# A change to a kernel

A Trainium2 kernel in raw Bass. Each change is traced through the code before it is run; then its result is given, and at the end why.

## The inputs

The reference program's inputs, by name, type and shape:

~~~text
L0_attn_x: float32 [8, 256, 128]
L0_attn_mask: int32 [4, 128]
L0_attn_Wq: float32 [128, 128]
L0_attn_bq: float32 [128]
L0_attn_Wk: float32 [128, 128]
L0_attn_bk: float32 [128]
L0_attn_Wv: float32 [128, 128]
L0_attn_bv: float32 [128]
L0_attn_Wo: float32 [128, 128]
L0_attn_bo: float32 [128]
L0_attn_embK: float32 [129, 8]
L0_attn_embV: float32 [129, 8]
L0_ffn_ln_gamma: float32 [128]
L0_ffn_ln_beta: float32 [128]
L0_ffn_Wr: float32 [8, 128]
L0_ffn_W12: float32 [8, 1024, 128]
L0_ffn_W3: float32 [8, 128, 512]
L0_c: float32 [8, 128]
L0_wmod: float32 [128, 768]
L1_attn_Wq: float32 [128, 128]
L1_attn_Wk: float32 [128, 128]
L1_attn_Wv: float32 [128, 128]
L1_ffn_w_gate: float32 [352, 128]
L1_ffn_w_up: float32 [352, 128]
L1_ffn_w_down: float32 [128, 352]
L1_c: float32 [8, 128]
L1_wmod: float32 [128, 768]
~~~

## The kernel

This version passes the check below. Parts that the changes do not touch are left out, as marked.

~~~python
from contextlib import ExitStack
import concourse.bass as bass
from concourse import mybir
F32 = mybir.dt.float32
BF16 = mybir.dt.bfloat16
I32 = mybir.dt.int32
U32 = mybir.dt.uint32
ALU = mybir.AluOpType
ACT = mybir.ActivationFunctionType
AX = mybir.AxisListType
P = 128
B, S = 8, 256
NT = B * S // P
TB = S // P
NH, DH = 16, 8
HG = NH // 2
QB = P // HG
NJ = S // QB
MRP = 64
UNITS = 16
# ... lines 21 to 27 left out
QBLK = 16
GA0, CB0, SB0, GB0, GA1, CB1, SB1, GB1 = range(8)
class Chain:
    def __init__(self, eng, sem, per=0, turn=0):
        self.eng, self.sem, self.per, self.at, self.turn = eng, sem, per, 0, turn
    def step(self, ins):
        self.at += 1
        ins.then_inc(self.sem, 1)
    def join(self, behind=0):
        self.eng.wait_ge(self.sem, self.turn * self.per + self.at - behind)
    def link(self, ins):
        self.step(ins)
        self.join()
    def end(self):
        assert self.at == self.per, (self.at, self.per)
# ... lines 43 to 53 left out
def program(nc, t, out):
    with ExitStack() as ctx:
        def sb(name, shape, dt=F32):
            return ctx.enter_context(nc.sbuf_tensor(name, shape, dt))
# ... lines 58 to 73 left out
        banks = [ctx.enter_context(nc.psum_tensor(f"bank{i}", [P, 512], F32)) for i in range(8)]
# ... lines 75 to 80 left out
def setup(nc, t, mem, banks):
    with ExitStack() as ctx:
        def sb(name, shape, dt=F32):
            return ctx.enter_context(nc.sbuf_tensor(name, shape, dt))
        def sem(name):
            return ctx.enter_context(nc.semaphore(name))
# ... lines 87 to 171 left out
def attention_rel(nc, t, mem, banks):
    with ExitStack() as ctx:
        def sb(name, shape, dt=F32):
            return ctx.enter_context(nc.sbuf_tensor(name, shape, dt))
        def sem(name):
            return ctx.enter_context(nc.semaphore(name))
# ... lines 178 to 198 left out
        negmax = sb("negmax", [P, 4, 2])
        probs = sb("probs", [P, 4, 2, S])
        sums = sb("sums", [P, 2, 2, NJ])
        inv = sb("inv", [P, 2, NJ])
# ... lines 203 to 214 left out
        S_bank, PT_bank, O_bank = banks[0:2], banks[2], banks[3:5]
        A_bank, C_bank, R_bank = banks[5], banks[6], banks[7]
# ... lines 217 to 223 left out
        a_full, a_free = sem("a_full"), sem("a_free")
# ... lines 225 to 229 left out
        scores_done, max_done, exp_done = sem("scores_done"), sem("max_done"), sem("exp_done")
        turned, pT_ready, pv_done = sem("turned"), sem("pT_ready"), sem("pv_done")
# ... lines 232 to 244 left out
        def _(sp):
# ... lines 246 to 261 left out
            def place_queries(b, par, s):
# ... lines 263 to 267 left out
                for q in range(QB):
                    sp.dma_start(Qr[q * DH:(q + 1) * DH, s, :, q, :], src[q, :, s, :, :]).then_inc(qr_in[s], 16)
            def gather_outputs(b, par):
# ... lines 271 to 276 left out
                for j in range(NJ):
                    c, at = j // HG, (j % HG) * QB
# ... lines 279 to 281 left out
            def batch(b, par, first, last):
# ... lines 283 to 285 left out
                if not last:
# ... lines 287 to 292 left out
            gather_outputs(B - 1, 1)
        @block.tensor
        def _(pe):
            def project(b, k):
                pe.wait_ge(a_free, 3 * b + k + 1)
                if k == 0:
                    pe.wait_ge(xn_ready, b + 1)
                    for c in range(TB):
                        mm = pe.transpose(A_bank[:, c * P:(c + 1) * P], xn[:, c, :], ident[:])
                elif k == 1:
                    pe.wait_ge(ht_ready, b + 1)
                    pe.matmul(A_bank[:, 0:S], W["WqT"][:], HT[:], start=True, stop=True)
                    mm = pe.matmul(A_bank[:, S:2 * S], W["WkT"][:], HT[:], start=True, stop=True)
                else:
                    for c in range(TB):
                        h = HT[:, c * P:(c + 1) * P]
                        pe.matmul(A_bank[:, c * P:(c + 1) * P], h, W["WvT"][:], start=True, stop=True)
                        q = A_bank[:, S + c * P:S + (c + 1) * P]
# ... lines 311 to 313 left out
            def scores(b, par, u):
# ... lines 315 to 319 left out
                pe.wait_ge(exp_done, b * UNITS + u + 1)
                for jj in range(2):
# ... lines 322 to 324 left out
                    at = jj * S
                    pe.matmul(S_bank[u % 2][:, at:at + S], Qc[:, s, j, :, :].rearrange("p q h -> p (q h)"),
                              keys[:, par, g, :], start=True, stop=False)
                    mm = pe.matmul(S_bank[u % 2][:, at + lo:at + hi], Qr[:, s, j, :, :].rearrange("p q h -> p (q h)"),
                                   EK[:, 240 - QB * j + lo:240 - QB * j + hi], start=False, stop=True)
                mm.then_inc(scores_done, 1)
            def turn(b, u):
                pe.wait_ge(exp_done, b * UNITS + u + 3)
                pe.wait_ge(pT_ready, b * UNITS + u + 2)
                for jj in range(2):
                    for c in range(2):
                        n = 2 * jj + c
                        mm = pe.transpose(PT_bank[:, n * P:(n + 1) * P], probs[:, u % 4, jj, c * P:(c + 1) * P], ident[:])
                mm.then_inc(turned, 1)
            def mix(b, u):
# ... lines 340 to 344 left out
                for jj in range(2):
                    j = 2 * jp + jj
                    for c in range(2):
                        mm = pe.matmul(O_bank[u % 2][:, jj * 192:(jj + 1) * 192], pT[:, u % 2, jj, c, :],
                                       VR[:, s, c, j, :], start=(c == 0), stop=(c == 1))
                mm.then_inc(pv_done, 1)
# ... lines 351 to 376 left out
            def batch(b, par, first, last):
                for k in range(UNITS + (3 if last else 0)):
# ... lines 379 to 384 left out
                    if not last and k in PROJECT_AT:
                        project(b + 1, PROJECT_AT.index(k))
                    if not first and k in FINISH_AT:
                        finish(b - 1, FINISH_AT.index(k))
                    if not first and k in ROUTE_AT:
                        route(b - 1, ROUTE_AT.index(k))
# ... lines 391 to 394 left out
            for k in range(2):
                finish(B - 1, k)
            for k in range(4):
                route(B - 1, k)
        @block.gpsimd
        def _(pool):
# ... lines 401 to 403 left out
            def far_keys(b, par):
                pool.wait_ge(k_ready, b + 1)
                for g in range(4):
# ... lines 407 to 409 left out
                    ins = pool.tensor_tensor(keys[:, par, g, cols], keys[:, par, g, cols], edge.broadcast_to([P, n]), ALU.add)
                ins.then_inc(keys_ready, 1)
            def spread_queries(b, s):
                pool.wait_ge(q_ready, b + 1)
                if not isinstance(b, int) or b:
                    pool.wait_ge(scores_done, UNITS * b - 8 + 8 * s)
                pool.tensor_tensor(Qc[:, s, :, :, :].rearrange("p j q h -> p (j q) h"),
                                   qT[:].unsqueeze(2).broadcast_to([P, S, HG]),
                                   head_mask[:, s, :].unsqueeze(1).broadcast_to([P, S, HG]), ALU.mult).then_inc(qc_ready, 1)
            def spread_values(b, par, s):
                pool.wait_ge(v_ready, b + 1)
                if not isinstance(b, int) or b:
                    pool.wait_ge(pv_done, b * UNITS - 8 + 8 * s + 2)
                pool.sem_inc(vr_wait, 1)
                for c in range(2):
                    pool.tensor_copy(VR[:, s, c, :, 0:64],
                                     V[:, par, c, 64 * s:64 * s + 64].unsqueeze(1).broadcast_to([P, NJ, 64])
                                     ).then_inc(vr_ready, 1)
            def batch(b, par, first, last):
                if not last:
# ... lines 430 to 433 left out
                if not last:
# ... lines 435 to 439 left out
                if not last:
# ... lines 441 to 446 left out
            for c in range(2):
                for j in range(NJ):
                    pool.dma_start(VR[:, 0, c, j, 64:64 + P], bass.AP(rv.tensor, (15 + 8 * c - j) * P, [[DH, P], [1, P]])
# ... lines 450 to 460 left out
            power(r_var, 2 * (B - 1), rvar, rrstd, r_rstd)
            power(r_var, 2 * (B - 1) + 1, rvar, rrstd, r_rstd)
        @block.scalar
        def _(act):
            def project(b, par, k):
                act.wait_ge(a_full, 3 * b + k + 1)
                if k == 0:
                    act.activation(HT[:], A_bank[:, 0:S], ACT.Identity, bias=modT[:, 1, bass.ds(b, 1)],
                                   scale=modT[:, 0, bass.ds(b, 1)]).then_inc(ht_ready, 1)
                    act.wait_ge(ht_ready, b + 1)
                elif k == 1:
                    if not isinstance(b, int) or b:
                        act.wait_ge(qc_ready, 2 * b)
                    act.activation(qT[:], A_bank[:, 0:S], ACT.Identity, bias=bq[:]).then_inc(q_ready, 1)
                    act.activation(keys[:, par, :, :], A_bank[:, S:2 * S].unsqueeze(1).broadcast_to([P, 4, S]),
                                   ACT.Identity, bias=bk[:]).then_inc(k_ready, 1)
                    act.wait_ge(k_ready, b + 1)
                else:
                    if not isinstance(b, int) or b:
                        act.wait_ge(q_sent, 16 * b)
                    act.activation(q_tok[:], A_bank[:, S:2 * S].rearrange("p (c d) -> p c d", c=TB),
                                   ACT.Identity).then_inc(q_tok_ready, 1)
                    act.activation(V[:, par, :, :], A_bank[:, 0:S].rearrange("p (c d) -> p c d", c=TB),
                                   ACT.Identity).then_inc(v_ready, 1)
                    act.wait_ge(v_ready, b + 1)
                act.sem_inc(a_free, 1)
            def exponent(b, par, u):
# ... lines 488 to 492 left out
                for jj in range(2):
                    j = 2 * jp + jj
                    a = act.activation(probs[:, u % 4, jj, :], S_bank[u % 2][:, jj * S:(jj + 1) * S], ACT.Exp,
                                       bias=negmax[:, u % 4, jj:jj + 1], accum_out=sums[:, par, s, j:j + 1])
                a.then_inc(exp_done, 1)
            def copy_turned(b, u):
                act.wait_ge(turned, b * UNITS + u + 5)
                act.wait_ge(pv_done, b * UNITS + u + 1)
                act.activation(pT[:, u % 2, :, :, :], PT_bank[:].rearrange("p (j c n) -> p j c n", j=2, c=2),
# ... lines 502 to 508 left out
            def batch(b, par, first, last):
                for k in range(UNITS + (3 if last else 0)):
# ... lines 511 to 515 left out
                    if not last and k in PROJECT_AT:
                        project(b + 1, 1 - par, PROJECT_AT.index(k))
# ... lines 518 to 521 left out
            act.sem_inc(exp_done, 2)
            act.sem_inc(turned, 4)
            act.sem_inc(pT_ready, 2)
            act.sem_inc(pv_done, 2)
            act.sem_inc(a_free, 1)
# ... lines 527 to 531 left out
            finish(B - 1)
            route(B - 1)
        @block.vector
        def _(dve):
# ... lines 536 to 545 left out
            def norm_in(b):
                own = Chain(dve, ln_step, 5, b)
# ... lines 548 to 550 left out
            def norm_out(b):
                dve.wait_ge(ln_rstd, b + 1)
                for c in range(TB):
                    a = dve.tensor_scalar(xn[:, c, :], X[:, bass.ds(TB * b + c, 1), :].rearrange("p c d -> p (c d)"),
                                          mv[:, c, 0:1], rstd[:, c:c + 1], ALU.subtract, ALU.mult)
                a.then_inc(xn_ready, 1)
            def row_max(b, u):
                dve.wait_ge(scores_done, b * UNITS + u + 1)
                dve.tensor_reduce(negmax[:, u % 4, :], S_bank[u % 2][:].rearrange("p (j n) -> p j n", j=2),
                                  AX.X, ALU.max, negate=True).then_inc(max_done, 1)
            def diagonal(b, par, u):
                s, jp = u // 8, u % 8
                dve.wait_ge(pv_done, b * UNITS + u + 3)
                dve.tensor_tensor(
                    om[:, u % 2, :, :].rearrange("p j (g d) -> p j g d", d=DH),
                    O_bank[u % 2][:, 0:384].rearrange("p (j g d) -> p j g d", j=2, d=DH),
                    pick[:].unsqueeze(1).unsqueeze(3).broadcast_to([P, 2, HG + QB, DH]), ALU.mult).then_inc(masked, 1)
                dve.wait_ge(masked, b * UNITS + u + 3)
                dve.tensor_reduce(o8[:, par, s, 2 * jp:2 * jp + 2, :],
                                  om[:, u % 2, :, :].rearrange("p j (g d) -> p j d g", d=DH),
                                  AX.X, ALU.add).then_inc(summed, 1)
            def normalise(b, par, s):
                dve.wait_ge(exp_done, b * UNITS + 8 * s + 10)
                dve.reciprocal(inv[:, s, :], sums[:, par, s, :]).then_inc(inv_done, 1)
                dve.wait_ge(inv_done, 2 * b + s + 4)
                dve.wait_ge(summed, b * UNITS + 8 * s + 8)
                dve.tensor_tensor(o8[:, par, s, :, :], o8[:, par, s, :, :],
                                  inv[:, s, :].unsqueeze(2).broadcast_to([P, NJ, DH]), ALU.mult).then_inc(normed, 1)
            def finish(b):
                dve.wait_ge(y_full, b + 1)
                dve.tensor_tensor(gated[:], C_bank[:, 0:S].rearrange("p (c d) -> p c d", c=TB),
                                  G[:, GA0, bass.ds(b, 1), :].broadcast_to([P, TB, P]), ALU.mult).then_inc(y_gated, 1)
# ... lines 583 to 585 left out
            def route(b, k):
                own = Chain(dve, r_step, 17, b)
                own.at = (0, 5, 14, 17)[k]
                if k < 2:
# ... lines 590 to 593 left out
                    else:
                        dve.wait_ge(r_rstd, 2 * b + 1)
                        for c in range(TB):
                            own.step(dve.tensor_scalar(stage[:, c, :], X[:, bass.ds(TB * b + c, 1), :].rearrange("p c d -> p (c d)"),
                                                       rmv[:, c, 0:1], rrstd[:, c:c + 1], ALU.subtract, ALU.mult))
                        own.join()
                        for op, kind in ((ALU.mult, CB0), (ALU.add, SB0)):
                            own.link(dve.tensor_tensor(stage[:], stage[:], G[:, kind, bass.ds(b, 1), :].broadcast_to([P, TB, P]), op))
                        moments(own, stage, rstats, rmv, rvar)
                        dve.sem_inc(r_var, 1)
                elif k == 2:
                    dve.wait_ge(r_rstd, 2 * b + 2)
                    for c in range(TB):
                        a = dve.tensor_scalar(stage[:, c, :], stage[:, c, :], rmv[:, c, 0:1], rrstd[:, c:c + 1],
                                              ALU.subtract, ALU.mult)
                    own.link(a)
                    for op, row in ((ALU.mult, gamma), (ALU.add, beta)):
                        own.link(dve.tensor_tensor(stage[:], stage[:], row[:].unsqueeze(1).broadcast_to([P, TB, P]), op))
# ... lines 612 to 616 left out
            def batch(b, par, first, last):
                for k in range(UNITS + (4 if last else 0)):
# ... lines 619 to 627 left out
                    if not last and k == 0:
                        norm_in(b + 1)
                    if not last and k == 1:
# ... lines 631 to 633 left out
                    if not first and k in ROUTE_AT:
                        route(b - 1, ROUTE_AT.index(k))
# ... lines 636 to 639 left out
            norm_in(0)
# ... lines 641 to 643 left out
            finish(B - 1)
            for k in range(4):
                route(B - 1, k)
def route(nc, t, mem, banks):
    with ExitStack() as ctx:
        def sb(name, shape, dt=F32):
            return ctx.enter_context(nc.sbuf_tensor(name, shape, dt))
        def sem(name):
            return ctx.enter_context(nc.semaphore(name))
        XN = mem["XN"]
        order = sb("order", [P, E])
        before = sb("before", [P, P], BF16)
# ... lines 656 to 660 left out
        thin = {k: sb(f"route_{k}", [P, NT]) for k in ("max", "sum", "inv")}
# ... lines 662 to 674 left out
        def _(pe):
            pe.wait_ge(w_in, 4 * 16)
            pe.wait_ge(sel_ready, 1)
            pe.matmul(banks[2][:, 0:NT * E], before[:], sel[:].rearrange("p t e -> p (t e)"), start=True, stop=False)
            for i in range(NT - 1):
                mm = pe.matmul(banks[2][:, (i + 1) * E:NT * E].rearrange("p (t e) -> p t e", e=E), all_ones[:],
                               sel[:, i, :].unsqueeze(1).broadcast_to([P, NT - 1 - i, E]),
# ... lines 682 to 684 left out
        def _(act):
            act.wait_ge(shifted, 1)
            act.activation(wide["prob"][:], wide["rest"][:], ACT.Exp).then_inc(exped, 1)
# ... lines 688 to 697 left out
        def _(dve):
            dve.wait_ge(w_in, 4 * 16)
            own = Chain(dve, dve_step)
            over_e = lambda v: v.unsqueeze(2).broadcast_to([P, NT, E])
            over_t = lambda v: v.unsqueeze(1).broadcast_to([P, NT, E])
# ... lines 703 to 710 left out
            own.link(dve.reciprocal(thin["inv"][:], thin["sum"][:]))
            own.link(dve.tensor_tensor(w["prob"], w["prob"], over_e(thin["inv"][:]), ALU.mult))
            src = w["prob"]
            for k in range(2):
# ... lines 715 to 717 left out
                own.link(dve.tensor_tensor(w["key"], w["eq"], over_t(order[:]), ALU.mult))
                own.link(dve.tensor_reduce(key, w["key"], AX.X, ALU.max))
                own.link(dve.tensor_tensor(chosen, w["key"], over_e(key), ALU.is_equal))
                if k == 0:
                    own.link(dve.scalar_tensor_tensor(out=w["rest"], in0=chosen, scalar=-2.0, in1=src,
                                                      op0=ALU.mult, op1=ALU.add))
# ... lines 724 to 726 left out
            own.link(dve.tensor_copy(w["rank"], banks[2][:, 0:NT * E].rearrange("p (t e) -> p t e", e=E)))
            for k in range(2):
                own.link(dve.tensor_tensor(w["tmp"], w["rank"], w[f"sel{k + 1}"], ALU.mult))
# ... lines 730 to 732 left out
            own.link(dve.tensor_tensor(mem["share"][:], v["best"], v["kept"], ALU.mult))
            own.link(dve.tensor_scalar(v["base"], v["bestkey"], -float(CAP), float(E * CAP), ALU.mult, ALU.add))
# ... lines 735 to 739 left out
            own.link(dve.tensor_tensor(v["flat"], v["flat"], v["kept"], ALU.mult))
            own.link(dve.tensor_tensor(v["flat"], v["flat"], spare[:], ALU.add))
            dve.tensor_copy(to[:], v["flat"]).then_inc(slots_ready, 1)
def experts(nc, t, mem, banks):
    with ExitStack() as ctx:
        def sb(name, shape, dt=F32):
            return ctx.enter_context(nc.sbuf_tensor(name, shape, dt))
        def sem(name):
            return ctx.enter_context(nc.semaphore(name))
# ... lines 749 to 779 left out
        def _(pe):
            pe.sem_inc(up_done, 2)
            with pe.Fori(0, E // 2) as i:
                for p in range(2):
# ... lines 784 to 786 left out
                    for c in range(ET):
                        mm = pe.transpose(banks[c // 4][:, (c % 4) * P:(c % 4 + 1) * P], xe[:, p, c, :], ident[:])
                    mm.then_inc(turned, 1)
                    pe.wait_ge(xeT_ready, 2 * e + 4)
                    for u in range(U):
                        f, half = u // 2, u % 2
                        pe.wait_ge(h_ready, e * U + u + 1)
                        for n in range(2):
                            mm = pe.matmul(banks[2 + 2 * (u % 2) + n][:, 0:H], W12[:, p, n * FF + f * P:n * FF + (f + 1) * P],
# ... lines 796 to 799 left out
                    for c in range(ET):
                        for f in range(FC):
                            mm = pe.matmul(banks[6 + c // 4][:, (c % 4) * P:(c % 4 + 1) * P], hT[:, p, f, c * P:(c + 1) * P],
# ... lines 803 to 807 left out
        def _(act):
            with act.Fori(0, E // 2) as i:
                for p in range(2):
                    e = 2 * i + p
                    act.wait_ge(turned, e + 1)
                    for n in range(2):
                        act.activation(xeT[:, p, n * 512:min(CAP, n * 512 + 512)], banks[n][:, 0:min(512, CAP - n * 512)],
                                       ACT.Identity).then_inc(xeT_ready, 1)
                    for u in range(U):
                        act.wait_ge(gu_full, e * U + u + 1)
                        act.activation(silu[:, u % 2, :], banks[2 + 2 * (u % 2)][:, 0:H], ACT.Silu).then_inc(silu_done, 1)
# ... lines 819 to 824 left out
        def _(dve):
# ... lines 826 to 830 left out
            with dve.Fori(0, E // 2) as i:
                for p in range(2):
                    e = 2 * i + p
                    for u in range(U):
                        f, half = u // 2, u % 2
                        dve.wait_ge(silu_done, e * U + u + 1)
                        dve.tensor_tensor(hT[:, p, f, half * H:(half + 1) * H], silu[:, u % 2, :],
                                          banks[3 + 2 * (u % 2)][:, 0:H], ALU.mult).then_inc(h_ready, 1)
                    dve.wait_ge(y_full, e + 1)
                    dve.wait_ge(y_out[p], i * 16 + 16)
                    dve.tensor_copy(ye[:, p, 0:4, :], banks[6][:].rearrange("p (c d) -> p c d", c=4)).then_inc(xe_copy, 1)
                    dve.tensor_copy(ye[:, p, 4, :], banks[7][:, 0:P]).then_inc(y_ready, 1)
def fp4_round(dve, own, jobs):
    blocks = lambda v: v.rearrange("p (b k) -> p b k", k=QBLK)
    wide = lambda v, n: v.unsqueeze(2).broadcast_to([v.shape[0], n // QBLK, QBLK])
    def steps(x, q, amax, inv, size, low, n):
# ... lines 847 to 849 left out
        yield lambda: dve.tensor_scalar(amax, amax, 1.0 / 6.0, 1e-12, ALU.mult, ALU.max)
        yield lambda: dve.reciprocal(inv, amax)
        yield lambda: dve.tensor_tensor(blocks(size), blocks(size), wide(inv, n), ALU.mult)
# ... lines 853 to 855 left out
        yield lambda: dve.tensor_scalar(low, low, 0.5, None, ALU.mult)
        for mid in (2.5, 3.5):
            yield lambda mid=mid: passed(low, mid)
        yield lambda: dve.tensor_scalar(size, size, 5.0, 2.0, ALU.is_gt, ALU.mult)
# ... lines 860 to 862 left out
        yield lambda: dve.tensor_tensor(blocks(q), blocks(low), wide(amax, n), ALU.mult)
# ... lines 864 to 871 left out
def ffn_weights(nc, t, mem, banks):
    with ExitStack() as ctx:
        def sb(name, shape, dt=F32):
            return ctx.enter_context(nc.sbuf_tensor(name, shape, dt))
        def sem(name):
            return ctx.enter_context(nc.semaphore(name))
        ident, WgT, WuT, WdT = (mem[k] for k in ("ident", "WgT", "WuT", "WdT"))
        N = 6 * P + FI
        raw = sb("w_raw", [P, N])
        size, low = sb("w_size", [P, N]), sb("w_low", [P, N])
        amax, inv = sb("w_amax", [P, N // QBLK]), sb("w_inv", [P, N // QBLK])
# ... lines 883 to 887 left out
        def _(sp):
            sp.wait_ge(cleared, 1)
            for m, name in enumerate(("w_gate", "w_up")):
                w = t[name]
                at = 3 * m * P
                sp.dma_start(raw[:, at:at + 2 * P].rearrange("p (c k) -> p c k", c=2),
                             w[0:2 * P].rearrange("(c p) k -> p c k", p=P)).then_inc(w_in, 16)
                sp.dma_start(raw[0:FI - 2 * P, at + 2 * P:at + 3 * P], w[2 * P:FI]).then_inc(w_in, 16)
            sp.dma_start(raw[:, 6 * P:N], t["w_down"]).then_inc(w_in, 16)
        @block.vector
        def _(dve):
            dve.memset(raw[:], 0.0).then_inc(cleared, 1)
            own = Chain(dve, step)
            dve.wait_ge(w_in, 5 * 16)
            cuts = [(0, 3 * P), (3 * P, 6 * P), (6 * P, N)]
            for do in fp4_round(dve, own, [(raw[:, a:z], raw[:, a:z], amax[:, a // QBLK:z // QBLK], inv[:, a // QBLK:z // QBLK],
# ... lines 904 to 907 left out
            for m, dst in enumerate((WgT, WuT)):
                dve.wait_ge(full, m + 1)
                dve.tensor_copy(dst[:], banks[m][:, 0:FI]).then_inc(copied, 1)
            dve.wait_ge(full, 3)
            dve.tensor_copy(WdT[:, 0:2, :], banks[2][:, 0:2 * P].rearrange("p (c n) -> p c n", c=2)).then_inc(copied, 1)
            dve.tensor_copy(WdT[0:FI - 2 * P, 2, :], banks[2][0:FI - 2 * P, 2 * P:3 * P]).then_inc(copied, 1)
        @block.tensor
        def _(pe):
            pe.wait_ge(w_ready, 1)
            for m in range(2):
                for at, w in CH:
                    mm = pe.transpose(banks[m][:, at:at + w], raw[0:w, 3 * m * P + at:3 * m * P + at + P], ident[0:w, 0:w])
                mm.then_inc(full, 1)
            for at, w in CH:
                mm = pe.transpose(banks[2][0:w, at:at + P], raw[:, 6 * P + at:6 * P + at + w], ident[:])
            mm.then_inc(full, 1)
def attention_causal(nc, t, mem, banks, out):
    with ExitStack() as ctx:
        def sb(name, shape, dt=F32):
            return ctx.enter_context(nc.sbuf_tensor(name, shape, dt))
        def sem(name):
            return ctx.enter_context(nc.semaphore(name))
# ... lines 930 to 936 left out
        index = sb("index", [P, 2, 2, TB], U32)
# ... lines 938 to 945 left out
        Q9 = sb("Q9", [9 * DH, 2, NH, S], BF16)
        K9 = sb("K9", [9 * DH, 2, NH, S], BF16)
        negmax = sb("L1_negmax", [P, 4, TB])
        probs = sb("L1_probs", [P, 4, TB, S])
        sums, inv = sb("L1_sums", [P, 2, TB, NH]), sb("L1_inv", [P, TB, NH])
        pT = sb("L1_pT", [P, 4, 3, P])
        att = sb("L1_att", [P, TB, P])
        hn = sb("hn", [P, TB, P])
        fmv, fvar, frstd = sb("ffn_mv", [P, TB, 2]), sb("ffn_var", [P, TB]), sb("ffn_rstd", [P, TB])
        fstats = sb("ffn_stats", [P, TB, 6])
        hqT = sb("hqT", [P, TB, P])
        gate = sb("ffn_gate", [P, TB, FI])
        mid = sb("ffn_mid", [P, TB, FI])
        size, low = sb("ffn_size", [P, TB, FI]), sb("ffn_low", [P, TB, FI])
        amax, qinv = sb("ffn_amax", [P, TB, FI // QBLK]), sb("ffn_qinv", [P, TB, FI // QBLK])
# ... lines 961 to 968 stand in the diff
        SPLIT_AT = (4, 5)
        GATHER_AT = (7, 8)
        FFN_AT = (5, 6, 7, 13, 14)
        QUANT_IN, QUANT_MID = (2, 4), (9, 12)
        FJ = len(FFN_AT)
        w_in = sem("L1_w_in")
        gathered, index_ready = sem("y_gathered"), sem("index_ready")
        pool_seen = sem("L1_pool_seen")
        half_neg_ready = sem("L1_half_neg_ready")
        pre_step, seen = sem("L1_pre_step"), sem("L1_seen")
        var_ready, rstd_ready, xn_ready = sem("L1_var_ready"), sem("L1_rstd_ready"), sem("L1_xn_ready")
        a_full, a_free = sem("L1_a_full"), sem("L1_a_free")
        ht_ready, qk_copied, qk_ready, v_ready, split_step, parts_ready = (
            sem(n) for n in ("L1_ht_ready", "L1_qk_copied", "L1_qk_ready", "L1_v_ready", "L1_split_step", "L1_parts_ready"))
        parts_sent, qk_in, sp_seen = sem("L1_parts_sent"), sem("L1_qk_in"), sem("L1_sp_seen")
# ... lines 984 to 990 stand in the diff
        f_full, f_free = sem("f_full"), sem("f_free")
        res_ready = sem("res_ready")
        stored = [sem(f"stored{p}") for p in range(2)]
        block = ctx.enter_context(nc.Block())
        out_v = out.rearrange("(b c p) d -> b p c d", c=TB, p=P)
        parts_dram = nc.dram_tensor("qk_parts_dram", [3, 2, P, S], BF16)
        def unit(b, n):
            return (b, n) if n < UNITS else (b + 1, n - UNITS)
        def spaced(todo, between):
            todo = list(todo)
            steps = between[1] - between[0] + 1
            return [(between[0] + n * steps // len(todo), do) for n, do in enumerate(todo)]
        def every_period(eng, period):
            period(0, 0, True, False)
            with eng.Fori(0, B // 2 - 1) as i:
                period(2 * i + 1, 1, False, False, i)
                period(2 * i + 2, 0, False, False, i)
            period(B - 1, 1, False, True, B // 2 - 1)
        @block.sync
        def _(sp):
            def place_parts(b, par):
# ... lines 1012 to 1015 left out
                if not isinstance(b, int) or b:
                    sp.wait_ge(scores_done, UNITS * (b - 1) + 1)
                for i in range(3):
                    for j in range(3):
                        rows = slice((3 * i + j) * DH, (3 * i + j + 1) * DH)
                        for dst, n, w in ((Q9, i, 0), (K9, j, 1)):
                            sp.dma_start(dst[rows, par, :, :], parts_dram.ap()[n, w].rearrange("(h d) s -> d h s", d=DH)
                                         ).then_inc(qk_in, 16)
            def period(b, par, first, last, half=0):
                if not last:
# ... lines 1026 to 1028 left out
            def store(b, par):
                sp.wait_ge(res_ready, b + 1)
                dst = out_v[b] if isinstance(b, int) else out_v[bass.ds(b, 1)].rearrange("b p c d -> p (b c) d")
# ... lines 1032 to 1035 left out
                sp.sem_inc(stored[p], 16)
            place_parts(0, 0)
            every_period(sp, period)
            store(B - 1, 1)
            for p in range(2):
                sp.wait_ge(stored[p], 16 + 16 * (B // 2))
        @block.tensor
# ... lines 1043 to 1048 stand in the diff
                        mm = pe.transpose(A_bank[:, c * P:(c + 1) * P], xn[:, c, :], ident[:])
                elif k == 1:
                    pe.wait_ge(ht_ready, b + 1)
                    pe.matmul(A_bank[:, 0:S], Wq[:], HT[:], start=True, stop=True)
                    mm = pe.matmul(A_bank[:, S:2 * S], Wk[:], HT[:], start=True, stop=True)
                else:
                    for c in range(TB):
                        mm = pe.matmul(A_bank[:, c * P:(c + 1) * P], HT[:, c * P:(c + 1) * P], Wv[:], start=True, stop=True)
                mm.then_inc(a_full, 1)
            def scores(b, par, h):
                if h == 0:
# ... lines 1060 to 1070 stand in the diff
                mm.then_inc(turned, 1)
# ... lines 1072 to 1092 stand in the diff
                    pe.wait_ge(m_ready, b + 1)
                    for c in range(TB):
                        for at, w in CH:
                            mm = pe.transpose(F_bank[c][0:w, at:at + P], mid[:, c, at:at + w], ident[:])
                else:
                    for c in range(TB):
                        for n, (at, w) in enumerate(CH):
                            mm = pe.matmul(F_bank[0][:, c * P:(c + 1) * P], mT[0:w, c, n, :], WdT[0:w, n, :],
                                           start=(n == 0), stop=(n == 2))
                mm.then_inc(f_full, 1)
            def period(b, par, first, last, half=0):
                for n in range(UNITS):
                    bb, u = unit(b, n + LEAD)
                    if not (last and bb is not b):
                        scores(bb, par if bb is b else 1 - par, u)
                    bb, u = unit(b, n + 2)
                    if not (last and bb is not b):
                        turn(bb, u)
                    mix(b, par, n)
# ... lines 1112 to 1118 stand in the diff
            for n in range(LEAD):
                scores(0, 0, n)
                if n >= 2:
# ... lines 1122 to 1128 stand in the diff
                if c == 0:
                    pool.wait_ge(index_ready, b + 1)
                    pool.sem_inc(pool_seen, 1)
                for k in range(2):
                    pool.indirect_dma_start(out=Y[:, par, c, k, :], out_offset=None, in_=mem["y"].ap(),
                                            in_offset=bass.IndirectOffsetOnAxis(ap=index[:, par, k, c:c + 1], axis=0)
                                            ).then_inc(gathered, 16)
            def norm(b, ffn):
                ready, v, r, done = (fvar_ready, fvar, frstd, frstd_ready) if ffn else (var_ready, var, rstd, rstd_ready)
                pool.wait_ge(ready, b + 1)
                pool.tensor_tensor(r[:], v[:], half_neg[:], ALU.pow).then_inc(done, 1)
            def split(b, k):
                own = Chain(pool, split_step, 4, b)
                own.at = 2 * k
                if k == 0:
                    pool.wait_ge(qk_ready, b + 1)
                    if not isinstance(b, int) or b:
# ... lines 1146 to 1157 left out
            def mask(b, h):
                pool.wait_ge(pT_copied, b * UNITS + h + 2)
                pool.tensor_tensor(pT[:, h % 4, 0:2, :], pT[:, h % 4, 0:2, :], causal[:], ALU.mult).then_inc(pT_masked, 1)
            def period(b, par, first, last, half=0):
                for n in range(UNITS):
                    bb, u = unit(b, n + 2)
                    if not (last and bb is not b):
                        mask(bb, u)
                    if not last and n == 0:
# ... lines 1167 to 1169 left out
                    if not last and n in SPLIT_AT:
                        split(b + 1, SPLIT_AT.index(n))
                    if not last and n in GATHER_AT:
                        gather(b + 2, par, GATHER_AT.index(n))
# ... lines 1174 to 1186 left out
            norm(B - 1, True)
            pool.wait_ge(gathered, (B + 1) * 4 * 16)
        @block.scalar
        def _(act):
            def project(b, par, k):
                act.wait_ge(a_full, 3 * b + k + 1)
                if k == 0:
                    act.activation(HT[:], A_bank[:, 0:S], ACT.Identity, bias=modT[:, 3, bass.ds(b, 1)],
                                   scale=modT[:, 2, bass.ds(b, 1)]).then_inc(ht_ready, 1)
                    act.wait_ge(ht_ready, b + 1)
                elif k == 1:
                    act.activation(qk[:, 0, :], A_bank[:, 0:S], ACT.Identity, scale=float(DH) ** -0.5).then_inc(qk_copied, 1)
                    act.activation(qk[:, 1, :], A_bank[:, S:2 * S], ACT.Identity).then_inc(qk_copied, 1)
                    act.wait_ge(qk_copied, 2 * b + 2)
                    act.sem_inc(qk_ready, 1)
                else:
                    act.activation(V[:, par, :, :, :],
                                   A_bank[:, 0:S].rearrange("p (c d) -> p c d", c=TB).unsqueeze(2).broadcast_to([P, TB, 2, P]),
                                   ACT.Identity).then_inc(v_ready, 1)
                    act.wait_ge(v_ready, b + 1)
# ... lines 1207 to 1217 stand in the diff
                act.wait_ge(turned, b * UNITS + h + 5)
                act.wait_ge(pv_done, b * UNITS + h + 1)
                act.activation(pT[:, h % 4, :, :], PT_bank[:, 0:3 * P].rearrange("p (n d) -> p n d", n=3),
                               ACT.Identity).then_inc(pT_copied, 1)
            def ffn(b, k):
                act.wait_ge(f_full, FJ * b + k + 1)
                if k == 0:
                    a = act.activation(hqT[:], F_bank[0][:, 0:S].rearrange("p (c d) -> p c d", c=TB), ACT.Identity)
                elif k == 1:
                    for c in range(TB):
                        a = act.activation(gate[:, c, :], F_bank[c][:, 0:FI], ACT.Silu)
                else:
                    for c in range(TB):
                        act.activation(mT[:, c, 0:2, :], F_bank[c][:, 0:S].rearrange("p (n d) -> p n d", n=2), ACT.Identity)
                        a = act.activation(mT[0:FI - 2 * P, c, 2, :], F_bank[c][0:FI - 2 * P, 2 * P:3 * P], ACT.Identity)
                a.then_inc(f_free, 1)
            def period(b, par, first, last, half=0):
                for n in range(UNITS):
                    bb, u = unit(b, n + 3)
                    if not (last and bb is not b):
                        exponent(bb, par if bb is b else 1 - par, u)
                    bb, u = unit(b, n + 2)
                    if not (last and bb is not b):
                        copy_turned(bb, u)
                    if not last and n in PROJECT_AT:
# ... lines 1243 to 1249 stand in the diff
            act.sem_inc(a_free, 1)
            act.sem_inc(f_free, 1)
            act.wait_ge(w_in, 4 * 16)
            for k in range(3):
                project(0, 0, k)
            for n in range(1, LEAD):
                exponent(0, 0, n - 1)
                if n >= 2:
                    copy_turned(0, n - 2)
            every_period(act, period)
            for k in (0, 1, 3):
                ffn(B - 1, k)
        @block.vector
        def _(dve):
# ... lines 1264 to 1273 left out
            def take_up(b, par):
                own = Chain(dve, pre_step, 11, b)
                x = X[:, bass.ds(TB * b, TB), :]
                dve.wait_ge(gathered, (b + 1) * 4 * 16)
                dve.tensor_copy(index[:, 1 - par, :, :], slot[:, :, bass.ds(TB * b + TB, TB)]).then_inc(index_ready, 1)
                yv = Y[:, par, :, :, :]
                for c in range(TB):
                    own.step(dve.tensor_scalar(y1[:, c, :], yv[:, c, 0, :], share[:, 0, bass.ds(TB * b + c, 1)], None, ALU.mult))
                own.join()
                for c in range(TB):
                    own.step(dve.scalar_tensor_tensor(out=y1[:, c, :], in0=yv[:, c, 1, :], scalar=share[:, 1, bass.ds(TB * b + c, 1)],
                                                      in1=y1[:, c, :], op0=ALU.mult, op1=ALU.add))
                own.join()
                own.link(dve.tensor_tensor(y1[:], y1[:], G[:, GB0, bass.ds(b, 1), :].broadcast_to([P, TB, P]), ALU.mult))
# ... lines 1288 to 1291 left out
            def norm_out(b):
                x = X[:, bass.ds(TB * b, TB), :]
                dve.wait_ge(rstd_ready, b + 1)
                if not isinstance(b, int) or b:
                    dve.wait_ge(a_full, 3 * b - 2)
                for c in range(TB):
                    a = dve.tensor_scalar(xn[:, c, :], x[:, c, :], mv[:, c, 0:1], rstd[:, c:c + 1], ALU.subtract, ALU.mult)
# ... lines 1299 to 1316 stand in the diff
                own = Chain(dve, ffn_step, 5 + 3 * TB + TB * FP4_STEPS + TB + TB * FP4_STEPS + 1, b)
                x = X[:, bass.ds(TB * b, TB), :]
                row = lambda kind: G[:, kind, bass.ds(b, 1), :].rearrange("p c d -> p (c d)")
                def norm_in():
                    moments(own, x, fstats, fmv, fvar)
                    dve.sem_inc(fvar_ready, 1)
                def norm_mod():
                    dve.wait_ge(frstd_ready, b + 1)
                    for c in range(TB):
                        own.step(dve.tensor_scalar(hn[:, c, :], x[:, c, :], fmv[:, c, 0:1], frstd[:, c:c + 1],
                                                   ALU.subtract, ALU.mult))
                    for op, kind in ((ALU.mult, CB1), (ALU.add, SB1)):
# ... lines 1329 to 1331 left out
                def gated():
                    dve.wait_ge(f_full, FJ * b + 3)
                    for c in range(TB):
                        own.step(dve.tensor_tensor(mid[:, c, :], gate[:, c, :], F_bank[c][:, 0:FI], ALU.mult))
                    own.join()
                    dve.sem_inc(f_free, 1)
                def signal(ready):
                    own.join()
                    dve.sem_inc(ready, 1)
                def finish():
                    dve.wait_ge(f_full, FJ * b + 5)
                    own.link(dve.tensor_tensor(fy[:], F_bank[0][:, 0:S].rearrange("p (c d) -> p c d", c=TB),
                                               G[:, GB1, bass.ds(b, 1), :].broadcast_to([P, TB, P]), ALU.mult))
                    dve.sem_inc(f_free, 1)
# ... lines 1346 to 1352 stand in the diff
                todo += spaced(fp4_round(dve, own, tiles(hn, P)), QUANT_IN)
                todo += [(QUANT_IN[1], lambda: signal(h_ready)), (8, gated)]
                todo += spaced(fp4_round(dve, own, tiles(mid, FI)), QUANT_MID)
                todo += [(QUANT_MID[1], lambda: signal(m_ready)), (15, finish)]
                return todo
# ... lines 1358 to 1363 stand in the diff
                    if not last and n == 0:
                        take_up(b + 1, 1 - par)
                    if not last and n == 1:
                        norm_out(b + 1)
# ... lines 1368 to 1374 stand in the diff
            norm_out(0)
            for n in range(LEAD):
                row_max(0, n)
            every_period(dve, period)
            for at, do in ffn_steps(B - 1, 1, B // 2 - 1):
                do()
def kernel(**inputs):
# ... lines 1382 to 1390 left out
    arrays = {
        "ident": np.eye(P, dtype=np.float32),
        "ones": np.ones((1, P), np.float32),
        "head_mask": eq(p // DH, np.arange(NH)).reshape(P, 2, HG),
# ... lines 1395 to 1401 left out
    arrays["x"] = np.asarray(inputs["L0_attn_x"]).reshape(B * S, P)
# ... lines 1403 to 1408 left out
    arrays["WqdT"] = np.ascontiguousarray(arrays["WqT"].reshape(P, NH, DH).swapaxes(1, 2).reshape(P, P))
    arrays["bqd"] = np.ascontiguousarray(arrays["bq"].reshape(NH, DH).T.reshape(1, P))
# ... lines 1411 to 1415 left out
    arrays["order"] = np.broadcast_to(E - np.arange(E), (P, E)).astype(np.float32)
# ... lines 1417 to 1427 left out
    out = nc.dram_tensor("out", (B * S, P), F32, kind="ExternalOutput").ap()
    program(nc, t, out)
    r = run_bass_kernel_spmd(nc, [{"in_" + k: a for k, a in arrays.items()}], core_ids=[0])
    return r.results[0]["out"].reshape(B, S, P)
~~~

## The check

Each version is built for the chip and then run in the instruction-level simulator with its race detector on. The run must end, and the outputs must be finite and agree with the reference within bounds. A version can fail by a data race, a semaphore race, a deadlock, NaN or inf, wrong values, a read of memory that it has not written, or a refusal by the build. The simulator fills memory that was never written with NaN and refuses most reads of bytes that still belong to an earlier tile. The race detector takes semaphore waits and drains, with what follows from them, as order. Queue order serves between TensorE's matmuls and transposes, except in the row-tile case below; on another engine it does not order a compute instruction's write after an earlier compute instruction's read, whatever the distance. It also counts as data races, when nothing orders them, two engines on one PSUM bank and 32-partition quadrant, reads included; two matmuls from different row tiles of one tiling mode into one bank and quadrant; and two Pool instructions in which different Q7 cores both read or both write the same 16 partitions, the cores being counted from each operand's start partition. A wait on an engine's compute instruction covers its earlier compute instructions. Most reads of SBUF or PSUM bytes last written under another tensor's name are refused, padding included.

## Change 1, to the kernel above

~~~diff
--- before.py
+++ after.py
@@ -961,8 +961,8 @@
         mT = sb("mT", [P, 2, 3, P])
         fy = sb("ffn_y", [P, TB, P])
         res = sb("res", [P, 2, TB, P])
-        S_bank, PT_bank, O_bank = banks[0:2], banks[2], banks[3:5]
-        A_bank, F_bank = banks[5], banks[6:8]
+        S_bank, PT_bank, O_bank = banks[0:4], banks[4], banks[5]
+        A_bank, F_bank = banks[6], banks[6:8]
         CH = [(0, P), (P, P), (2 * P, FI - 2 * P)]
         LEAD = 4
         PROJECT_AT = (2, 3, 4)
@@ -984,7 +984,7 @@
         scores_done, max_done, exp_done = sem("L1_scores_done"), sem("L1_max_done"), sem("L1_exp_done")
         turned, pT_copied, pT_masked, pv_done = (
             sem(n) for n in ("L1_turned", "L1_pT_copied", "L1_pT_masked", "L1_pv_done"))
-        att_step = sem("L1_att_step")
+        att_step, inv_ready, read_out = sem("L1_att_step"), sem("L1_inv_ready"), sem("L1_read_out")
         fvar_ready, frstd_ready = sem("ffn_var_ready"), sem("ffn_rstd_ready")
         ffn_step = sem("ffn_step")
         h_ready, m_ready = sem("ffn_h_ready"), sem("ffn_m_ready")
@@ -1043,6 +1043,8 @@
         def _(pe):
             def project(b, k):
                 pe.wait_ge(a_free, 3 * b + k + 1)
+                if k == 0 and not (isinstance(b, int) and b < 2):
+                    pe.wait_ge(f_free, FJ * (b - 2) + 5)
                 if k == 0:
                     pe.wait_ge(xn_ready, b + 1)
                     for c in range(TB):
@@ -1060,11 +1062,11 @@
                     pe.wait_ge(qk_in, (b + 1) * 18 * 16)
                 pe.wait_ge(exp_done, b * UNITS + h + 1)
                 for c in range(TB):
-                    mm = pe.matmul(S_bank[h % 2][:, c * S:(c + 1) * S], Q9[:, par, h, c * P:(c + 1) * P], K9[:, par, h, :],
+                    mm = pe.matmul(S_bank[h % 4][:, c * S:(c + 1) * S], Q9[:, par, h, c * P:(c + 1) * P], K9[:, par, h, :],
                                    start=True, stop=True)
                 mm.then_inc(scores_done, 1)
             def turn(b, h):
-                pe.wait_ge(exp_done, b * UNITS + h + 3)
+                pe.wait_ge(exp_done, b * UNITS + h + 5)
                 pe.wait_ge(pT_copied, b * UNITS + h + 1)
                 for n, (c, kc) in enumerate(((0, 0), (1, 1), (1, 0))):
                     mm = pe.transpose(PT_bank[:, n * P:(n + 1) * P], probs[:, h % 4, c, kc * P:(kc + 1) * P], ident[:])
@@ -1072,21 +1074,23 @@
             def mix(b, par, h):
                 if h == 0:
                     pe.wait_ge(v_ready, b + 1)
-                    pe.wait_ge(att_step, 4 * b + 1)
+                    pe.wait_ge(read_out, b + 1)
                 pe.wait_ge(pT_masked, b * UNITS + h + 1)
                 vals = [V[:, par, kc, :, :].rearrange("p r d -> p (r d)")[:, h * DH:h * DH + P] for kc in range(2)]
-                O = O_bank[par]
+                O = O_bank
                 pe.matmul(O[:, h * DH:h * DH + P], pT[:, h % 4, 0, :], vals[0], start=True, stop=True)
                 one = O[:, S + h * DH:S + h * DH + P]
                 pe.matmul(one, pT[:, h % 4, 2, :], vals[0], start=True, stop=False)
                 pe.matmul(one, pT[:, h % 4, 1, :], vals[1], start=False, stop=True).then_inc(pv_done, 1)
-            def ffn(b, k):
+            def ffn(b, k, alone=False):
                 pe.wait_ge(f_free, FJ * b + k + 1)
                 if k == 0:
                     pe.wait_ge(h_ready, b + 1)
                     for c in range(TB):
                         mm = pe.transpose(F_bank[0][:, c * P:(c + 1) * P], hn[:, c, :], ident[:])
                 elif k in (1, 2):
+                    if k == 1 and not alone:
+                        pe.wait_ge(a_free, 3 * (b + 3) + 1)
                     for c in range(TB):
                         mm = pe.matmul(F_bank[c][:, 0:FI], hqT[:, c, :], (WgT, WuT)[k - 1][:], start=True, stop=True)
                 elif k == 3:
@@ -1112,7 +1116,7 @@
                     if not last and n in PROJECT_AT:
                         project(b + 1, PROJECT_AT.index(n))
                     if not first and n in FFN_AT:
-                        ffn(b - 1, FFN_AT.index(n))
+                        ffn(b - 1, FFN_AT.index(n), last)
             pe.wait_ge(w_in, 4 * 16)
             for k in range(3):
                 project(0, k)
@@ -1122,7 +1126,7 @@
                     turn(0, n - 2)
             every_period(pe, period)
             for k in range(FJ):
-                ffn(B - 1, k)
+                ffn(B - 1, k, True)
         @block.gpsimd
         def _(pool):
             def gather(b, par, c):
@@ -1207,11 +1211,11 @@
                 act.sem_inc(a_free, 1)
             def exponent(b, par, h):
                 if h == 0:
-                    act.wait_ge(att_step, 4 * b + 1)
+                    act.wait_ge(inv_ready, b + 1)
                 act.wait_ge(max_done, b * UNITS + h + 1)
                 act.wait_ge(turned, b * UNITS + h + 1)
                 for c in range(TB):
-                    a = act.activation(probs[:, h % 4, c, :], S_bank[h % 2][:, c * S:(c + 1) * S], ACT.Exp,
+                    a = act.activation(probs[:, h % 4, c, :], S_bank[h % 4][:, c * S:(c + 1) * S], ACT.Exp,
                                        bias=negmax[:, h % 4, c:c + 1], accum_out=sums[:, par, c, h:h + 1])
                 a.then_inc(exp_done, 1)
             def copy_turned(b, h):
@@ -1243,7 +1247,7 @@
                         project(b + 1, 1 - par, PROJECT_AT.index(n))
                     if not first and n in FFN_AT and FFN_AT.index(n) in (0, 1, 3):
                         ffn(b - 1, FFN_AT.index(n))
-            act.sem_inc(exp_done, 2)
+            act.sem_inc(exp_done, 4)
             act.sem_inc(turned, 4)
             act.sem_inc(pT_copied, 1)
             act.sem_inc(pv_done, 4)
@@ -1299,18 +1303,20 @@
                 a.then_inc(xn_ready, 1)
             def row_max(b, h):
                 dve.wait_ge(scores_done, b * UNITS + h + 1)
-                dve.tensor_reduce(negmax[:, h % 4, :], S_bank[h % 2][:].rearrange("p (c n) -> p c n", c=TB),
+                dve.tensor_reduce(negmax[:, h % 4, :], S_bank[h % 4][:].rearrange("p (c n) -> p c n", c=TB),
                                   AX.X, ALU.max, negate=True).then_inc(max_done, 1)
-            def attended(b, par):
-                own = Chain(dve, att_step, 4, b)
-                own.at = 5
+            def outputs(b, par):
+                dve.wait_ge(exp_done, b * UNITS + UNITS + 4)
+                dve.reciprocal(inv[:], sums[:, par, :, :]).then_inc(inv_ready, 1)
+                dve.wait_ge(inv_ready, b + 3)
+                dve.wait_ge(pv_done, b * UNITS + UNITS + 4)
+                dve.tensor_tensor(att[:].rearrange("p c (h d) -> p c h d", d=DH),
+                                  O_bank[:].rearrange("p (c h d) -> p c h d", c=TB, d=DH)[:, :, 0:NH, :],
+                                  inv[:].unsqueeze(3).broadcast_to([P, TB, NH, DH]), ALU.mult).then_inc(read_out, 1)
+            def attended(b):
+                own = Chain(dve, att_step, 2, b)
                 x = X[:, bass.ds(TB * b, TB), :]
-                dve.wait_ge(exp_done, b * UNITS + UNITS + 2)
-                own.link(dve.reciprocal(inv[:], sums[:, par, :, :]))
-                dve.wait_ge(pv_done, b * UNITS + UNITS + 4)
-                own.link(dve.tensor_tensor(att[:].rearrange("p c (h d) -> p c h d", d=DH),
-                                           O_bank[par][:].rearrange("p (c h d) -> p c h d", c=TB, d=DH)[:, :, 0:NH, :],
-                                           inv[:].unsqueeze(3).broadcast_to([P, TB, NH, DH]), ALU.mult))
+                dve.wait_ge(read_out, b + 2)
                 own.link(dve.tensor_tensor(att[:], att[:], G[:, GA1, bass.ds(b, 1), :].broadcast_to([P, TB, P]), ALU.mult))
                 own.link(dve.tensor_tensor(x, x, att[:], ALU.add))
             def ffn_steps(b, par, count):
@@ -1346,7 +1352,7 @@
                     dve.wait_ge(stored[par], 16 * (count + 1))
                     dve.tensor_tensor(res[:, par, :, :], x, fy[:], ALU.add).then_inc(res_ready, 1)
                     own.end()
-                todo = [(1, lambda: attended(b, par)), (1, norm_in), (2, norm_mod)]
+                todo = [(-1, lambda: outputs(b, par)), (1, lambda: attended(b)), (1, norm_in), (2, norm_mod)]
                 def tiles(x, n):
                     return [(x[:, c, :], x[:, c, :], amax[:, c, 0:n // QBLK], qinv[:, c, 0:n // QBLK], size[:, c, 0:n],
                              low[:, c, 0:n], n) for c in range(TB)]
@@ -1358,6 +1364,8 @@
             def period(b, par, first, last, half=0):
                 todo = ffn_steps(b - 1, 1 - par, half) if not first else []
                 for n in range(UNITS):
+                    if n == 0 and todo:
+                        todo.pop(0)[1]()
                     bb, u = unit(b, n + LEAD)
                     if not (last and bb is not b):
                         row_max(bb, u)
@@ -1368,7 +1376,8 @@
                     for at, do in todo:
                         if at == n:
                             do()
-            dve.sem_inc(att_step, 5)
+            dve.sem_inc(inv_ready, 2)
+            dve.sem_inc(read_out, 1)
             dve.wait_ge(w_in, 4 * 16)
             dve.tensor_copy(index[:, 0, :, :], slot[:, :, 0:TB]).then_inc(index_ready, 1)
             take_up(0, 0)
~~~

### Trace

1. The hunks in order.
- Banks: `S_bank` becomes banks 0-3, `PT_bank` bank 4, `O_bank` bank 5 (one bank), `A_bank` bank 6, and `F_bank` stays banks 6 and 7. So `A_bank` and `F_bank[0]` are one bank.
- Semaphores: `inv_ready` and `read_out` are added beside `att_step`.
- `project` (tensor): a new wait on `f_free` at k = 0.
- `scores`, `turn`: index `h % 4`, and the `exp_done` target of `turn` goes from +3 to +5.
- `mix`: waits on `read_out`, single `O`. `ffn` gets `alone` and a wait on `a_free` at k = 1.
- Period and tail of the tensor queue: pass `last` or `True` for `alone`.
- `exponent`: waits on `inv_ready`, reads `S_bank[h % 4]`. The `exp_done` seed goes from 2 to 4.
- Vector: `row_max` uses `h % 4`; `attended` is split into `outputs` and `attended`; `todo` gains an entry at -1, popped at n = 0; seeds become `inv_ready` 2 and `read_out` 1.

2. Score banks. `scores` waits `exp_done, b * UNITS + h + 1`. With seed 4, the exponent of unit m (counted from 0) brings the count to m + 5. Unit m's score matmul therefore waits for unit m - 4, the last user of bank m % 4. For m = 4 it needs 5, which exponent 0 gives. `negmax[:, h % 4, ...]` is rewritten by `row_max(h)` behind `scores_done` of h, hence behind exponent h - 4. This closes.

3. `turn` waits `exp_done` at m + 5, exactly exponent m. In the prologue at n = 2, `turn(0, 0)` needs 5, and the scalar queue issues `exponent(0, 0)` at its own n = 1. In period 0 at n = 0, `turn(0, 2)` needs 7, given by `exponent(0, 2)` in the prologue. Does `probs[:, h % 4]` get overwritten early? `exponent` still waits `turned` at m + 1; with seed 4 that is turn m - 4. This closes.

4. Single `O_bank`. `mix(b, par, 0)` waits `read_out, b + 1`; seed 1 serves b = 0, and b = 1 needs `outputs(0)`. `outputs(0)` needs `exp_done` 0 + 16 + 4 = 20, which is seed 4 plus 16 exponents, and `pv_done` 20, which is seed 4 plus 16 mixes. All 16 mixes of batch 0 are in period 0. The vector queue pops `outputs(0)` at n = 0 of period 1, before `row_max(1, 4)`. Bank 5 is read behind `pv_done` and rewritten behind `read_out`, so the vector read and the matmul write are ordered.

5. Could `exponent(1, 0)` block on `inv_ready`? It is issued in period 0 at n = 13 (n + 3 = 16) and needs `inv_ready` 2, the seed. `exponent(2, 0)` needs 3, produced by `outputs(0)`. `sums` is indexed by parity, so batch 2 rewrites what the reciprocal of batch 0 read, in order. Inside `outputs`, the multiply waits `inv_ready, b + 3`: for b = 0 that is seed 2 plus the reciprocal itself. `attended` waits `read_out, b + 2`, seed 1 plus one multiply. This closes, and `att` has its writer ahead of the read.

6. The shared bank 6, direction project after ffn. The seed is `act.sem_inc(f_free, 1)`. `ffn` on the tensor queue waits `f_free, FJ * b + k + 1`. The scalar queue adds one for k = 0, 1 and 3 through `a.then_inc(f_free, 1)`, and the vector queue one each in `gated` and `finish`. So with FJ = 5, after `ffn(b, k)` is consumed the count is 5b + k + 2.

7. The new wait is `pe.wait_ge(f_free, FJ * (b - 2) + 5)` inside `project`. By hand:
- `project(0, 0)` and `project(1, 0)` carry int b below 2, so the wait is skipped. `project(1, 0)` sits in period 0.
- The first loop trip is `period(2 * i + 1, 1, False, False, i)` at i = 0, period 1. At n = 2, since `PROJECT_AT = (2, 3, 4)`, it calls `project(b + 1, 0)`, i.e. batch 2. That b is an expression, so the wait is emitted with target 5 * 0 + 5 = 5.
What is `f_free` then? Period 0 has `first` true, so `if not first and n in FFN_AT` issued no `ffn`. The count is the seed, 1.

8. Can the missing 4 increments arrive from elsewhere? A count of 5 means `ffn(0, 3)` has been consumed (5 * 0 + 3 + 2 = 5). The tensor part of `ffn(0, ...)` is issued in period 1 as `ffn(b - 1, FFN_AT.index(n), last)` with `FFN_AT = (5, 6, 7, 13, 14)`, so n = 5 at the earliest. That stands behind the n = 2 wait on the same tensor queue. The scalar `ffn(0, 0)` waits `f_full` 1 and the vector `gated` waits `f_full` 3; both counts come only from the tensor queue's `mm.then_inc(f_full, 1)`. So nothing raises `f_free` past 1. An instruction's semaphore wait holds the engine's stream, each engine having its own program counter, as the Trainium skill's Architecture page says; the tensor instructions behind the wait do not supply it.

9. Is a different target met by an off-by-one reading? The batch finished before `project(b)` in period b - 1 is b - 3, fully consumed at 5(b - 3) + 6 = 5b - 9. The written target is 5b - 5, four higher, and refers to `ffn(b - 2, 3)` of the same period. For b = 2 the count needed for what is really earlier would be 1, already there. The written 5 is out of reach on every schedule. Extra increments in left-out lines would also have loosened the passing code's own waits, which match a seed of 1 and five per batch exactly.

10. The other direction. `ffn` at k = 1 waits `a_free, 3 * (b + 3) + 1`. Project (b, k) consumed gives 3b + k + 2, so `project(b + 2, 2)` gives 3b + 10, equal to the target, and this is the project of the same period. But `ffn` at k = 0 writes `F_bank[0][:, c * P:(c + 1) * P]`, bank 6, at n = 5 with waits on `f_free` and `h_ready` only. The scalar read of `A_bank` for project k = 2, issued at n = 4, has no printed order against it. On the Trainium skill's PSUM page, a tensor write beside a scalar read on one bank and quadrant collides. That would be a possible race, but its first instance is at n = 5 of period 1, behind the stuck wait.

11. Before the stall: prologue and period 0 use bank 6 for projections only and no `ffn` touches it, and steps 2 to 5 ordered the score, transpose and output banks. `todo.pop(0)` removes the -1 entry once, and the tail runs the whole list in order. New operands are PSUM reads with one PSUM input on the vector engine, which is legal.

12. Ranking: the wait in step 7 is certain and is reached first, in period 1 at n = 2; the race in step 10 lies behind it. The forecast is that the tensor queue stops for `f_free` at 5 with the count at 1, and the other queues then wait on it for ever.

Verdict before the run: it deadlocks (chance of passing: 3 in 100).

### Result

The version deadlocked.

~~~text
DeadlockException: Deadlock detected!
simulate(): machine quiescent with 7 timeline(s) still parked — deadlock:
  Core 0: PE waits for ACT, ACT waits for PE.
  The program has branches, so an instruction said to be still to come may never run.
  Core 0: PE is stuck at I-5154 (RegisterAlu, just before kernel.py:1051): f_free (Sem228) is 1 and must be >= 5. ACT I-6601 (Activation, kernel.py:1229) would add 1, but comes 32 instructions after I-8738, where ACT is stuck; 19 more instructions would add to it.
  Core 0: ACT is stuck at I-8738 (FusedRegOps, just before kernel.py:1198): L1_a_full (Sem201) is 6 and must be >= 7. PE I-5157 (Matmult, kernel.py:1051) would add 1, but comes 2 instructions after I-5154, where PE is stuck; 5 more instructions would add to it.
  Core 0: DVE is stuck at I-7404 (TensorReduce, kernel.py:1306): L1_scores_done (Sem212) is 23 and must be >= 24. PE I-5089 (Matmult, kernel.py:1065) adds 1 on each pass of its loop, and PE is stuck in that loop at I-5154; 43 more instructions would add to it.
  Core 0: PL is stuck at I-6074 (TensorTensor, kernel.py:1164): L1_pT_copied (Sem216) is 22 and must be >= 23. ACT I-6504 (Activation, kernel.py:1224) adds 1 on each pass of its loop, and ACT is stuck in that loop at I-8738; 45 more instructions would add to it.
  Core 0: SP is stuck at I-4746 (DMACopy, kernel.py:1013): L1_parts_ready (Sem208) is 2 and must be >= 3. PL I-6110 (EventSemaphore, just before kernel.py:1164) would add 1, but comes 17 instructions after I-6074, where PL is stuck; 1 more instruction would add to it.
~~~

## Trying a fix

Step 7 found it: PE's `f_free` is 1 against 5, and ACT's `L1_a_full` is 6 against 7 behind it. The target must name the finished batch b - 3, FJ * (b - 2) + 1; step 10's late `a_free` wait must precede `ffn`'s first write of bank 6.

~~~diff
--- before.py
+++ after.py
@@ -1045,5 +1045,5 @@
                 pe.wait_ge(a_free, 3 * b + k + 1)
                 if k == 0 and not (isinstance(b, int) and b < 2):
-                    pe.wait_ge(f_free, FJ * (b - 2) + 5)
+                    pe.wait_ge(f_free, FJ * (b - 2) + 1)
                 if k == 0:
                     pe.wait_ge(xn_ready, b + 1)
@@ -1086,10 +1086,10 @@
                 pe.wait_ge(f_free, FJ * b + k + 1)
                 if k == 0:
+                    if not alone:
+                        pe.wait_ge(a_free, 3 * (b + 3) + 1)
                     pe.wait_ge(h_ready, b + 1)
                     for c in range(TB):
                         mm = pe.transpose(F_bank[0][:, c * P:(c + 1) * P], hn[:, c, :], ident[:])
                 elif k in (1, 2):
-                    if k == 1 and not alone:
-                        pe.wait_ge(a_free, 3 * (b + 3) + 1)
                     for c in range(TB):
                         mm = pe.matmul(F_bank[c][:, 0:FI], hqT[:, c, :], (WgT, WuT)[k - 1][:], start=True, stop=True)
~~~

For b = 2 the `f_free` target is the seed, 1; for b = 3 it is 6, reached by `finish(0)` before period 2. The moved `a_free` wait needs 10 in period 1, which `project(2, 2)` on the scalar queue supplies at n = 4, before the tensor queue's n = 5. In the last period `alone` skips it, since no projection is left there. The counts close; the remaining risk is a use of `att_step` or a bank in left-out lines. Chance of passing: 90 in 100.

The patched version passed the check.

The pass confirms the two waits as placed together; neither hunk was run without the other, so the pass does not prove the moved `a_free` wait, and the patched version was not run on a chip. The patch cures the fault: projections and `ffn` now take bank 6 in turns. It keeps every bank assignment of the change and gives up only `ffn` k = 0 beside the scalar read of project k = 2, an overlap that the shared bank forbids.

## Why change 1 failed

The deciding rule comes from the code: a wait cannot be met by work queued behind it on the same engine, nor by increments on other engines that themselves wait for that work, as those on `f_free` wait here for the tensor queue's `f_full`. Before the change `A_bank` was bank 5 and `F_bank` banks 6 and 7, so neither user needed a wait on the other.

For the fault of step 10, not reached in the first run, the rule is that the first write by `ffn` into the shared bank has to stand behind the last scalar read of it; a wait at k = 1 comes after the transposes of k = 0.

A chip would hang too: the Trainium skill's page on debugging hangs names unsatisfiable semaphore waits as a cause.

The trace in hindsight. Steps 7 and 8 decided it: target 5, count 1, and further increments that depend on tensor work behind the wait. Step 9's arithmetic recounts too: 5b - 9 available against 5b - 5 asked, and the patched version asks for exactly 5b - 9. Step 9 inferred that left-out lines add nothing to `f_free`; the printed count of 1 bears that out up to the stall. Step 10's second fault, `ffn` k = 0 writing bank 6 at n = 5 beside the scalar read of `A_bank`, was not reached in the first run. The patched version orders that pair by the `a_free` wait at k = 0, so no run shows the race by itself.

To carry over. When a new wait makes one user of a shared PSUM bank wait for the other, compute its target for the first trip from the seed, and check that no increment it needs, on whatever engine, depends on work queued behind the wait on the waiting engine. Then check which phases really use the shared bank, and put the wait before the first of them.
